# A change to a kernel

A Trainium2 kernel in raw Bass. Each change is traced through the code before it is run; then its result is given, and at the end why.

## The inputs

The reference program's inputs, by name, type and shape:

~~~text
x: float32 [8, 128, 512]
ctx_4096: float32 [8, 128, 512]
mask_BxSxS2_bk0: bool [8, 128, 128]
L0_attn_up_w: float32 [128, 512]
L0_attn_gate_w: float32 [128, 512]
L0_attn_local_point: float32 [128]
L0_attn_local_approx_output: float32 [512, 128]
L0_attn_fuse_weight: float32 [512, 128, 6]
L0_attn_discount_factor: float32 [6]
L0_attn_ffn_gate_w: float32 [1248, 512]
L0_attn_ffn_up_w: float32 [1248, 512]
L0_attn_ffn_down_w: float32 [512, 1248]
L0_xattn_position_bias: float32 [32, 128, 128]
L0_xattn_ln_weight: float32 [512]
L0_xattn_w_q: float32 [4096, 512]
L0_xattn_w_k: float32 [4096, 512]
L0_xattn_w_v: float32 [4096, 512]
L0_xattn_w_out: float32 [512, 4096]
L0_ffn_Wg: float32 [1376, 512]
L0_ffn_Wu: float32 [1376, 512]
L0_ffn_Wd: float32 [512, 1376]
L0_ffn_ag: float32 [1376]
L0_ffn_au: float32 [1376]
L0_ffn_ad: float32 [512]
~~~

## The kernel

This version passes the check below. Parts that the changes do not touch are left out, as marked.

~~~python
from contextlib import ExitStack
import concourse.bass as bass
from concourse import mybir
P = 128
F32 = mybir.dt.float32
F32R = mybir.dt.float32r
U8 = mybir.dt.uint8
U32 = mybir.dt.uint32
I32 = mybir.dt.int32
ALU = mybir.AluOpType
ACT = mybir.ActivationFunctionType
AX_X = mybir.AxisListType.X
BATCH, SEQ, D = 8, 128, 512
HALVES = 2
HB = BATCH // HALVES
N = HB * SEQ
C = D // P
TT = N // P
HEADS = 32
GH = 4
GROUPS = HEADS // GH
# ... lines 22 to 25 left out
F1 = -(-1248 // P)
F3 = -(-1376 // P)
LN_EPS = 1e-5
RMS_EPS = 1e-5
MASKED = 1e30
A1, T1 = 1 + F1, POLY + F1
AX0, TX0 = HALVES * A1, HALVES * T1
A30, T30 = AX0 + HALVES * HEADS, TX0 + HALVES * HEADS
POLY_STEPS = 3 + ORDERS
STAGE_V = 4
# ... lines 36 to 41 stand in the diff
COLS = COL_AU + F3
PEEL1, PEEL3 = 3, 4
SCANS = (GROUPS - 2) * GH
SCAN = F3 * 3 * D // SCANS
assert SCAN * SCANS == F3 * 3 * D and SCAN <= 2 * N
LOW_BITS = 0xFFF
LOOP1, LOOP3 = (F1 - 1 - PEEL1) // 2, (F3 - 1 - PEEL3) // 2
def decoder_kernel(nc, xT, ctxT, x_tok, mask, consts, ad, a1, b1, ax, bx, wv, bias, w3, out):
    with ExitStack() as ctx:
        def sb(name, shape, dt=F32):
            return ctx.enter_context(nc.sbuf_tensor(name, shape, dt))
        def two(name, shape, dt=F32):
            return [sb(f"{name}{i}", shape, dt) for i in range(2)]
        def sem(name):
            return ctx.enter_context(nc.semaphore(name))
# ... lines 57 to 60 left out
        feat_hi, feat_lo = two("feat_hi", [P, C, N], F32R), two("feat_lo", [P, C, N], F32R)
        ctx_hi, ctx_lo = two("ctx_hi", [P, C, N], F32R), two("ctx_lo", [P, C, N], F32R)
        tile_hi, tile_lo = two("tile_hi", [P, N], F32R), two("tile_lo", [P, N], F32R)
        gated = sb("gated", [P, N])
        pair0, pair1 = sb("pair0", [P, 2 * N]), sb("pair1", [P, 2 * N])
        hidden = [pair0[:, 0:N], pair0[:, N:]]
        delta, delta_kept = pair1[:, 0:N], pair1[:, N:]
# ... lines 68 to 77 stand in the diff
        mask_u8 = mask_words[:].bitcast(U8)
        mask_add = sb("mask_add", [P, BATCH, P])
        row_valid = sb("row_valid", [P, BATCH])
        row_max, neg_max = sb("row_max", [P, HB]), sb("neg_max", [P, HB])
        row_sum, row_inv = sb("row_sum", [P, HB]), sb("row_inv", [P, HB])
        resid = sb("resid", [P, HALVES * TT, D])
        normed = sb("normed", [P, TT, D])
# ... lines 85 to 88 left out
        scale, rms_scale = sb("scale", [P, TT]), sb("rms_scale", [P, TT])
        neg_mean = sb("neg_mean", [P, TT])
        exponent = sb("exponent", [P, TT])
        ident = sb("ident", [P, P])
        table_in, table_out = sb("table_in", [P, 1]), sb("table_out", [P, 1])
        bank = [ctx.enter_context(nc.psum_tensor(f"bank{i}", [P, 512], F32)) for i in range(4)]
        acc = [ctx.enter_context(nc.psum_tensor(f"acc{t}", [P, D], F32)) for t in range(TT)]
        a_dma, b_dma = [sem("a_dma0"), sem("a_dma1")], [sem("b_dma0"), sem("b_dma1")]
        gate_dma = sem("gate_dma")
        chunk_dma = [sem(f"chunk_dma{c}") for c in range(C)]
        stage_dma = sem("stage_dma")
        bias_dma = [sem("bias_dma0"), sem("bias_dma1")]
        const_dma, mask_dma, resid_dma, out_dma = sem("const_dma"), sem("mask_dma"), sem("resid_dma"), sem("out_dma")
        a_hi_ok, a_lo_ok, b_hi_ok, b_lo_ok = sem("a_hi_ok"), sem("a_lo_ok"), sem("b_hi_ok"), sem("b_lo_ok")
        stage_hi_ok, stage_lo_ok = sem("stage_hi_ok"), sem("stage_lo_ok")
        tile_hi_ok, tile_lo_ok = sem("tile_hi_ok"), sem("tile_lo_ok")
        feat_hi_ok, feat_lo_ok = sem("feat_hi_ok"), sem("feat_lo_ok")
        first_mm = sem("first_mm")
        a_used = sem("a_used")
        b_used = sem("b_used")
        score_mm, prob_t_mm, pv_mm, v_mm = sem("score_mm"), sem("prob_t_mm"), sem("pv_mm"), sem("v_mm")
        feat_mm = sem("feat_mm")
        acc_full = sem("acc_full")
        silu_ok, hidden_ok = sem("silu_ok"), sem("hidden_ok")
        poly_ok, ratio_in, ratio_ok = sem("poly_ok"), sem("ratio_in"), sem("ratio_ok")
        q_ok, k_ok, v_ok = sem("q_ok"), sem("k_ok"), sem("v_ok")
        biased_ok, masked_ok, neg_max_ok, exp_ok = sem("biased_ok"), sem("masked_ok"), sem("neg_max_ok"), sem("exp_ok")
        inv_ok, prob_ok, prob_t_ok = sem("inv_ok"), sem("prob_ok"), sem("prob_t_ok")
# ... lines 117 to 122 stand in the diff
        last_stats = sem("last_stats")
        last_moments, last_scale = sem("last_moments"), sem("last_scale")
        last_sum, last_offset, last_act_ok = sem("last_sum"), sem("last_offset"), sem("last_act_ok")
        last_ok, last_out_dma = sem("last_ok"), sem("last_out_dma")
        table_in_ok = sem("table_in_ok")
        ident_set, ident_ok = sem("ident_set"), sem("ident_ok")
        block = ctx.enter_context(nc.Block())
        def staged(k):
            return C + k
        @block.sync
        def _(sp):
            def load_a(n, par, src):
                if not isinstance(n, int) or n >= 2:
                    sp.wait_ge(a_lo_ok, n)
# ... lines 137 to 141 left out
            def load_bias(g, par, src):
                if not isinstance(g, int) or g >= 2:
                    sp.wait_ge(biased_ok, (g - 1) * GH)
                sp.dma_start(bias_sb[par][:], src).then_inc(bias_dma[par], 16)
            sp.dma_start(a_raw[0][:, 0:C * P], a1[0][:, 0:C * P]).then_inc(gate_dma, 16)
            for c in range(1, C):
                sp.dma_start(stage[:, c * N:(c + 1) * N], xT[0][:, c * N:(c + 1) * N]).then_inc(chunk_dma[c], 16)
            sp.dma_start(a_raw[0][:, C * P:], a1[0][:, C * P:]).then_inc(a_dma[0], 16)
# ... lines 150 to 170 left out
            def load_piece(k, par):
                sp.wait_ge(piece_free, k + 1)
                sp.dma_start(pair0[:, 0:SCAN] if par == 0 else pair1[:, 0:SCAN],
                             pieces[:, bass.ds(k * SCAN, SCAN)]).then_inc(piece_dma[par], 16)
# ... lines 175 to 201 left out
            for t in range(TT - 1):
                sp.wait_ge(last_act_ok, t + 1)
                sp.dma_start(out[1, t], resid[:, TT + t, :]).then_inc(last_out_dma, 16)
            sp.wait_ge(last_ok, 1)
            sp.dma_start(out[1, TT - 1][:P // 2], resid[:P // 2, 2 * TT - 1, :]).then_inc(last_out_dma, 16)
            sp.wait_ge(last_out_dma, (TT + 1) * 16)
        @block.gpsimd
        def _(pool):
            pool.memset(ident[:], 0.0).then_inc(ident_set, 1)
            pool.wait_ge(ident_set, 1)
            pool.memset(exponent[:], -0.5)
            pool.affine_select(out=ident[:], in_=ident[:], compare_op=ALU.not_equal, fill=1.0, base=0,
                               pattern=[[-1, P]], channel_multiplier=1).then_inc(ident_ok, 1)
# ... lines 215 to 217 left out
            def load_stage(k, src):
                pool.wait_ge(stage_lo_ok, k + staged(-1))
# ... lines 220 to 227 left out
            def scales(p):
                pool.wait_ge(moments_ok, p + 1)
                ins = inverse_root(scale[:], variance, LN_EPS)
                if p < 2:
                    for factor in (variance, rms_scale[:]):
# ... lines 233 to 235 left out
                        ins = pool.tensor_tensor(rms_scale[:], factor, scale[:], ALU.mult)
                    ins.then_inc(root_step, 1)
                    roots[0] += 1
                    pool.wait_ge(root_step, roots[0])
                    ins = inverse_root(rms_scale[:], rms_scale[:], RMS_EPS)
                ins.then_inc(scale_ok, 1)
            load_stage(1, xT[1])
# ... lines 243 to 248 stand in the diff
            for h in range(HALVES):
                load_stage(h * GROUPS + (STAGE_V + 1), wv[1])
                scales(1 + h)
                with pool.Fori(1, GROUPS) as i:
                    load_stage(i + (h * GROUPS + STAGE_V + 1), wv[i + 1])
                if h == 0:
                    pool.wait_ge(top_ok, 1)
                    pool.partition_all_reduce(piece_all[:, 1:2], piece_all[:, 0:1], P, bass.bass_isa.ReduceOp.max).then_inc(all_ok, 1)
                    pool.wait_ge(all_ok, 1)
                    pool.tensor_copy(low_flag[:], piece_all[:, 1:2]).then_inc(flag_ok, 1)
            def add_scaled(p, t):
                pool.wait_ge(acc_read, p * TT + t + 1)
                x = resid[:, (p % 2) * TT + t, :]
                pool.tensor_tensor(x, normed[:, t, :], x, ALU.add).then_inc(acc_sum, 1)
# ... lines 263 to 266 left out
            for t in range(TT):
                pool.wait_ge(part_ok, t + 1)
                pool.dma_start(out[0, t], resid[:, t, :]).then_inc(out_dma, 16)
            for t in range(TT - 1):
                add_scaled(5, t)
            for t in range(TT):
                pool.wait_ge(last_moments, t + 1)
                inverse_root(scale[:, t:t + 1], moments[:, t, 1:2], LN_EPS).then_inc(last_scale, 1)
            pool.wait_ge(out_dma, TT * 16)
        @block.tensor
        def _(pe):
            def passes(out_ap, w_hi, w_lo, x_hi, x_lo, start, stop):
                products = [(w_hi, x_hi)] + [(w_hi, x_lo)] * (x_lo is not None) + [(w_lo, x_hi)] * (w_lo is not None)
                for k, (w, x) in enumerate(products):
                    mm = pe.matmul(out_ap, w, x, start=start and k == 0, stop=stop and k == len(products) - 1,
                                   skip_group_check=True)
                return mm
            def project(bank_, par, which, half, x_hi=feat_hi, x_lo=feat_lo, low=True):
                for c in range(C):
                    mm = passes(bank_[:], a_hi[par][:, which, c, :], a_lo[par][:, which, c, :] if low else None,
                                x_hi[half][:, c, :], x_lo[half][:, c, :], c == 0, c == C - 1)
                return mm
            def down(m, par, part, first=False, last=False, low=True):
                pe.wait_ge(b_lo_ok, m + 1)
                pe.wait_ge(tile_lo_ok, m + 1)
                for t in range(TT):
                    if first and part > 0:
                        pe.wait_ge(acc_read, (part - 1) * TT + t + 1)
                    rows = slice(t * P, (t + 1) * P)
                    mm = passes(acc[t][:], tile_hi[par][:, rows], tile_lo[par][:, rows], b_hi[par][:],
                                b_lo[par][:] if low else None,
                                first, last)
                    if last and t < TT - 1:
                        mm.then_inc(acc_full, 1)
                mm.then_inc(b_used, 1)
            def transposes(p, c, bank_, src):
                pe.wait_ge(operand_ok, (p + 1) * TT)
# ... lines 304 to 311 stand in the diff
                mm.then_inc(v_mm, 1)
            def gate(a, par, half, done, low=True):
                pe.wait_ge(a_lo_ok, a + 2)
                pe.wait_ge(silu_ok, done)
                project(bank[0], par, 0, half, low=low).then_inc(first_mm, 1)
            def up(par, half, done, low=True):
                pe.wait_ge(hidden_ok, done)
                project(bank[1], par, 1, half, low=low).then_inc(a_used, 1)
            pe.wait_ge(ident_ok, 1)
            for h in range(HALVES):
                a0, t0, s0 = h * A1, h * T1, h * F1
# ... lines 323 to 326 left out
                if h == 0:
                    pe.wait_ge(a_lo_ok, 1)
                    for c in range(C):
                        pe.wait_ge(stage_lo_ok, c + 1)
                        mm = passes(bank[0][:], a_hi[0][:, 0, c, :], a_lo[0][:, 0, c, :],
                                    feat_hi[0][:, c, :], feat_lo[0][:, c, :], c == 0, c == C - 1)
                    mm.then_inc(first_mm, 1)
                    pe.wait_ge(a_lo_ok, 2)
                else:
                    pe.wait_ge(a_lo_ok, a0 + 2)
                    pe.wait_ge(stage_lo_ok, staged(1))
                    pe.wait_ge(silu_ok, s0)
                    project(bank[0], a0 % 2, 0, h).then_inc(first_mm, 1)
                    pe.wait_ge(hidden_ok, s0)
                project(bank[1], a0 % 2, 1, h).then_inc(a_used, 1)
                if h > 0:
                    down(t0 - 1, (t0 - 1) % 2, h - 1, last=True)
                pe.wait_ge(a_lo_ok, a0 + 3)
                pe.wait_ge(poly_ok, h * POLY_STEPS + 1)
                project(bank[0], (a0 + 1) % 2, 0, h).then_inc(first_mm, 1)
                pe.wait_ge(poly_ok, h * POLY_STEPS + 4)
                pe.wait_ge(tile_lo_ok, t0 + 1)
                project(bank[1], (a0 + 1) % 2, 1, h).then_inc(a_used, 1)
# ... lines 350 to 358 left out
            f, a, h = F1 - 1, 2 * A1 - 1, 1
            transposes(0, 0, bank[2], normed)
            gate(a, a % 2, h, s0 + f)
            transposes(0, 1, bank[3], normed)
            up(a % 2, h, s0 + f)
            pe.wait_ge(feat_lo_ok, 1)
            transposes(0, 2, bank[2], normed)
# ... lines 366 to 451 stand in the diff
                    gate(a, (A30 + h * F3 + sf) % 2, h, done, low=low)
# ... lines 453 to 466 stand in the diff
                gate(A30 + 2, A30 % 2, 0, s0 + 2, low=low)
                down(T30, T30 % 2, 4, first=True, low=low)
                up(A30 % 2, 0, s0 + 2, low=low)
                down(T30 + 1, (T30 + 1) % 2, 4, low=low)
                for f in range(3, PEEL3):
                    step3(f, f, 0)
                with pe.Fori(0, LOOP3) as i:
# ... lines 474 to 480 left out
                pe.wait_ge(feat_lo_ok, 3 * C + 1)
                transposes(3, 2, bank[2], x1)
                pe.wait_ge(feat_lo_ok, 3 * C + 2)
# ... lines 484 to 486 left out
                pe.wait_ge(feat_lo_ok, 4 * C)
# ... lines 488 to 505 left out
        def _(act):
            act.dma_start(stage[:, 0:N], xT[0][:, 0:N]).then_inc(chunk_dma[0], 16)
            act.wait_ge(table_in_ok, 1)
            act.activation(table_out[:], table_in[:], ACT.Exp)
            def split_a(n, par):
                act.wait_ge(a_dma[par], n * 8 + (16 - 8 * par))
                if not isinstance(n, int) or n >= 2:
                    act.wait_ge(a_used, n - 1)
                act.activation(a_hi[par][:].rearrange("p w c k -> p (w c k)"), a_raw[par][:], ACT.Copy).then_inc(a_hi_ok, 1)
            def split_b(m, par):
# ... lines 516 to 518 left out
                act.activation(b_hi[par][:], b_raw[par][:], ACT.Copy).then_inc(b_hi_ok, 1)
            def split_stage(k, hi):
                act.wait_ge(stage_dma, k * 16)
                act.activation(hi[:].rearrange("p c n -> p (c n)"), stage[:], ACT.Copy).then_inc(stage_hi_ok, 1)
            def tile_from(m, par, src):
                if not isinstance(m, int) or m >= 2:
                    act.wait_ge(b_used, m - 1)
                act.activation(tile_hi[par][:], src, ACT.Copy).then_inc(tile_hi_ok, 1)
            def silu(a, done, last_block, f):
                act.wait_ge(first_mm, a + 1)
                act.wait_ge(hidden_ok, done)
                if last_block:
                    act.activation(gated[:], bank[0][:], ACT.Silu, scale=const[:, bass.ds(f + COL_AG, 1)]).then_inc(silu_ok, 1)
                else:
                    act.activation(gated[:], bank[0][:], ACT.Silu).then_inc(silu_ok, 1)
            def feed(a, apar, m, mpar, done, last_block=False, f=0, split_next=True, between=None):
# ... lines 535 to 540 left out
                act.wait_ge(hidden_ok, done + 1)
                tile_from(m, mpar, hidden[mpar])
            def chunk(p, c, bank_):
                act.wait_ge(feat_mm, p * C + c + 1)
                if p < 2:
                    act.activation(feat_hi[p % 2][:, c, :], bank_[:], ACT.Copy,
                                   scale=const[:, COL_LNW + c:COL_LNW + c + 1]).then_inc(feat_hi_ok, 1)
                else:
# ... lines 549 to 555 stand in the diff
            act.wait_ge(gate_dma, 16)
            split_half_a(0)
            for c in range(C):
                act.wait_ge(chunk_dma[c], 16)
                act.activation(feat_hi[0][:, c, :], stage[:, c * N:(c + 1) * N], ACT.Copy).then_inc(stage_hi_ok, 1)
            act.wait_ge(a_dma[0], 16)
            split_half_a(1)
            act.wait_ge(const_dma, 16)
            act.wait_ge(ratio_in, 1)
            act.activation(ratio[:], ratio_log[:], ACT.Exp).then_inc(ratio_ok, 1)
            for h in range(HALVES):
                a0, t0, s0 = h * A1, h * T1, h * F1
# ... lines 568 to 572 left out
                act.wait_ge(a_used, a0 + 1)
# ... lines 574 to 583 left out
                act.wait_ge(hidden_ok, s0 + 1)
# ... lines 585 to 592 left out
            a, m, done = 2 * A1 - 1, TX0 - 1, HALVES * F1 - 1
            chunk(0, 0, bank[2])
            silu(a, done, False, 0)
            chunk(0, 1, bank[3])
            split_a(a + 1, (a + 1) % 2)
            chunk(0, 2, bank[2])
            split_b(m, m % 2)
# ... lines 600 to 605 stand in the diff
                n = g * GH + j
                if behind == 0:
                    split_stage(STAGE_V + 1, wv_hi)
                act.wait_ge(first_mm, n + (AX0 + 1))
                if behind >= 1:
                    act.wait_ge(score_mm, n)
                act.activation(q_sb[:], bank[0][:], ACT.Copy).then_inc(q_ok, 1)
                split_a(n + (AX0 + 1), (AX0 + j + 1) % 2)
# ... lines 614 to 620 stand in the diff
                    tile_from(n + (TX0 - 1), (TX0 + j - 1) % 2, bank[1][:])
                if has_values:
                    copy_values(n + (HB + 1), bank[3], 1 - gpar, j)
                if feature_part is not None:
                    chunk(feature_part, j, bank[2])
                exponentials(n)
                if j == GH - 1 and has_next:
                    act.wait_ge(v_mm, n + (HB + 1))
                    act.wait_ge(stage_dma, g * 16 + 16 * (STAGE_V + 2))
                    act.activation(wv_hi[:].rearrange("p c n -> p (c n)"), stage[:], ACT.Copy).then_inc(stage_hi_ok, 1)
            def copy_probs(n, behind=2):
                act.wait_ge(prob_t_mm, n)
                if behind >= 2:
                    act.wait_ge(pv_mm, n - 1)
                act.activation(prob_t[:], bank[2][:], ACT.Copy).then_inc(prob_t_ok, 1)
            def exponentials(n):
                act.wait_ge(neg_max_ok, n + 1)
# ... lines 638 to 644 stand in the diff
                head(0, j, 0, behind=min(j, 2))
            with act.Fori(0, (GROUPS - 2) // 2) as i:
                for e in (1, 2):
                    for j in range(GH):
                        head(i * 2 + e, j, e % 2)
            for j in range(GH):
                head(GROUPS - 1, j, 1, feature_part=1)
# ... lines 652 to 659 left out
            s0 = HALVES * F1
# ... lines 661 to 667 left out
            act.wait_ge(pv_mm, HN)
            tile_from(T30 - 1, (T30 - 1) % 2, bank[3][:])
            split_b(T30, T30 % 2)
            act.wait_ge(hidden_ok, s0 + 1)
# ... lines 672 to 687 left out
            act.wait_ge(hidden_ok, s0 + f + 1)
# ... lines 689 to 697 left out
            for t in range(TT - 1):
                act.wait_ge(last_offset, t + 1)
                x = resid[:, TT + t, :]
                act.activation(x, x, ACT.Identity, scale=scale[:, t:t + 1], bias=neg_mean[:, t:t + 1]).then_inc(last_act_ok, 1)
# ... lines 702 to 704 left out
        def _(dve):
            def low(out_ap, whole, high):
# ... lines 707 to 782 left out
            def normalise(p, k):
# ... lines 784 to 793 left out
                if p < 2:
                    after_steps()
                    for t in range(TT):
                        dve.tensor_scalar(normed[:, t, :], resid[:, (p % 2) * TT + t, :], rms_scale[:, t:t + 1], None,
                                          ALU.mult).then_inc(operand_ok, 1)
            dve.memset(table_in[:], 0.0).then_inc(table_in_ok, 1)
            def split_half_a(which):
                dve.wait_ge(a_hi_ok, which + 1)
                low(a_lo[0][:, which].rearrange("p c k -> p (c k)"), a_raw[0][:, which * C * P:(which + 1) * C * P],
                    a_hi[0][:, which].rearrange("p c k -> p (c k)").bitcast(F32)).then_inc(a_lo_ok, 1)
            split_half_a(0)
            for c in range(C):
                dve.wait_ge(stage_hi_ok, c + 1)
                low(feat_lo[0][:, c, :], stage[:, c * N:(c + 1) * N], feat_hi[0][:, c, :].bitcast(F32)).then_inc(stage_lo_ok, 1)
# ... lines 808 to 812 left out
            for h in range(HALVES):
                a0, t0, s0, p0 = h * A1, h * T1, h * F1, h * POLY_STEPS
# ... lines 815 to 818 left out
                dve.wait_ge(first_mm, a0 + 1)
                dve.tensor_scalar(delta, bank[0][:], const[:, COL_POINT:COL_POINT + 1], None, ALU.subtract).then_inc(poly_ok, 1)
                dve.wait_ge(poly_ok, p0 + 1)
                dve.tensor_tensor(delta_kept, delta, delta, ALU.mult).then_inc(poly_ok, 1)
                dve.wait_ge(poly_ok, p0 + 2)
                dve.scalar_tensor_tensor(out=delta_kept, in0=delta_kept, scalar=THD ** 2, in1=delta,
                                         op0=ALU.is_le, op1=ALU.mult).then_inc(poly_ok, 1)
                if h == 0:
                    dve.wait_ge(ratio_ok, 1)
                dve.wait_ge(a_used, a0 + 1)
                if h > 0:
                    dve.wait_ge(tile_lo_ok, t0)
                tile_rest(t0, t0 % 2, bank[1][:])
                dve.scalar_tensor_tensor(out=hidden[(t0 + 1) % 2], in0=bank[1][:], scalar=ratio[:, 0:1], in1=delta,
                                         op0=ALU.mult, op1=ALU.mult).then_inc(poly_ok, 1)
# ... lines 834 to 836 left out
                for m in range(1, POLY):
                    if m + 1 < POLY:
                        dve.wait_ge(poly_ok, p0 + 3 + m)
                        dve.wait_ge(tile_lo_ok, t0 + m)
                        dve.scalar_tensor_tensor(out=hidden[(t0 + m + 1) % 2], in0=hidden[(t0 + m) % 2],
                                                 scalar=ratio[:, m:m + 1], in1=(delta if m < KEEP_ORDER else delta_kept),
                                                 op0=ALU.mult, op1=ALU.mult).then_inc(poly_ok, 1)
# ... lines 844 to 847 left out
                product(a0 + 1, s0, t0 + POLY, (t0 + POLY) % 2, False, 0)
                split_b(t0 + POLY, (t0 + POLY) % 2)
                dve.wait_ge(hidden_ok, s0 + 1)
                tile_rest(t0 + POLY, (t0 + POLY) % 2, hidden[(t0 + POLY) % 2])
                if h == 0:
                    step1(1, 1, after=lambda: split_stage(1, feat_hi[1], feat_lo[1]))
                    step1(2, 2, after=lambda: split_stage(2, ctx_hi[0], ctx_lo[0]))
# ... lines 855 to 860 stand in the diff
                    step1(2, 2, before=lambda: normalise(0, 0))
                with dve.Fori(0, LOOP1) as i:
# ... lines 863 to 868 stand in the diff
            chunk(0, 1, bank[3])
            split_a(a + 1, (a + 1) % 2)
            product(a, done, m, m % 2, False, 0)
            chunk(0, 2, bank[2])
            split_b(m, m % 2)
            dve.wait_ge(hidden_ok, done + 1)
            tile_rest(m, m % 2, hidden[m % 2])
            chunk(0, 3, bank[3])
            def head(g, j, gpar, half, behind=2, feature_part=None, has_next=True, past_half=None, before=None):
                n = g * GH + j
                if behind == 0:
                    split_stage(STAGE_V + 1, wv_hi, wv_lo)
                if behind >= 1:
                    divide(n, half if past_half is None else past_half)
                split_a(n + (AX0 + 1), (AX0 + j + 1) % 2)
                if behind >= 1:
                    split_b(n + (TX0 - 1), (TX0 + j - 1) % 2)
                if before is not None:
                    before()
                dve.wait_ge(score_mm, n + 1)
                dve.wait_ge(bias_dma[gpar], g * 8 + (16 - 8 * gpar))
                dve.tensor_tensor(score[:], bank[0][:].rearrange("p (b k) -> p b k", b=HB),
                                  bias_sb[gpar][:, j * SEQ:(j + 1) * SEQ].unsqueeze(1).broadcast_to([P, HB, SEQ]),
                                  ALU.add).then_inc(biased_ok, 1)
                dve.wait_ge(mask_ok, 2)
                dve.wait_ge(biased_ok, n + 1)
                for b in range(HB):
                    ins = dve.tensor_tensor_reduce(score[:, b, :], score[:, b, :], mask_add[:, half * HB + b, :], 1.0, -3e38,
                                                   ALU.add, ALU.max, row_max[:, b:b + 1])
                ins.then_inc(masked_ok, 1)
                dve.wait_ge(masked_ok, n + 1)
                dve.tensor_scalar(neg_max[:], row_max[:], -1.0, None, ALU.mult).then_inc(neg_max_ok, 1)
                if behind >= 1:
                    tile_rest(n + (TX0 - 1), (TX0 + j - 1) % 2, bank[1][:])
                if feature_part is not None:
                    chunk(feature_part, j, bank[2])
                if j == GH - 1 and has_next:
                    split_stage(g + (STAGE_V + 2), wv_hi, wv_lo)
            def look_at(k, par):
                dve.wait_ge(piece_dma[par], k * 8 + (16 - 8 * par))
                dve.tensor_scalar(piece[par], piece[par], LOW_BITS, None, ALU.bitwise_and).then_inc(piece_bits, 1)
                dve.wait_ge(piece_bits, k + 1)
                dve.tensor_reduce(piece_top[:, bass.ds(k, 1)], piece[par], AX_X, ALU.max).then_inc(piece_free, 1)
            def divide(n, half):
                dve.wait_ge(exp_ok, n)
                dve.reciprocal(row_inv[:], row_sum[:]).then_inc(inv_ok, 1)
# ... lines 915 to 921 stand in the diff
            for j in range(GH):
                head(0, j, 0, 0, behind=min(j, 2), before=ends.get(j))
            with dve.Fori(0, (GROUPS - 2) // 2) as i:
                for e in (1, 2):
                    for j in range(GH):
                        head(i * 2 + e, j, e % 2, 0,
                             before=lambda: look_at(i * (2 * GH) + ((e - 1) * GH + j), j % 2))
            dve.wait_ge(piece_free, SCANS + 2)
            dve.tensor_reduce(piece_all[:, 0:1], piece_top[:], AX_X, ALU.max).then_inc(top_ok, 1)
# ... lines 931 to 944 left out
            s0 = HALVES * F1
# ... lines 946 to 954 left out
            dve.wait_ge(hidden_ok, s0 + 1)
# ... lines 956 to 970 left out
            dve.wait_ge(hidden_ok, s0 + f + 1)
# ... lines 972 to 980 left out
            last = TT - 1
            for t in range(TT):
# ... lines 983 to 986 left out
                dve.tensor_tensor(normed[:, t, :], acc[t][:], ad_sb[:], ALU.mult).then_inc(acc_read, 1)
            x = resid[:, TT + last, :]
            dve.wait_ge(acc_read, 6 * TT)
            dve.tensor_tensor(x, normed[:, last, :], x, ALU.add).then_inc(last_sum, 1)
            def measured(t):
# ... lines 992 to 995 left out
                dve.bn_stats(stats[:, t, :], resid[:, TT + t, :]).then_inc(last_stats, 1)
                dve.wait_ge(last_stats, t + 1)
                dve.bn_aggr(moments[:, t, :], stats[:, t, :]).then_inc(last_moments, 1)
            def offset(t):
                dve.wait_ge(last_scale, t + 1)
                dve.scalar_tensor_tensor(out=neg_mean[:, t:t + 1], in0=moments[:, t, 0:1], scalar=-1.0,
                                         in1=scale[:, t:t + 1], op0=ALU.mult, op1=ALU.mult).then_inc(last_offset, 1)
# ... lines 1003 to 1007 left out
            dve.tensor_scalar(x, x, moments[:, last, 0:1], scale[:, last:TT], ALU.subtract, ALU.mult).then_inc(last_ok, 1)
# ... lines 1009 to 1013 left out
def kernel(**inputs):
# ... lines 1015 to 1018 left out
    def feature_major(x):
        return x.reshape(HALVES, N, C, P).transpose(0, 3, 2, 1).reshape(HALVES, P, C * N)
# ... lines 1021 to 1023 left out
    def out_maps(w, tiles):
        w = np.concatenate([w.T, np.zeros((tiles * P - w.shape[1], D), w.dtype)])
        return w.reshape(tiles, P, D)
    def columns(v, tiles):
        v = np.concatenate([v, np.zeros(tiles * P - v.shape[0], v.dtype)])
        return v.reshape(tiles, P).T
    def pair(w0, w1, tiles):
        return np.concatenate([in_maps(w0, tiles), in_maps(w1, tiles)], axis=2)
# ... lines 1032 to 1038 stand in the diff
            columns(g["L0_attn_local_point"], 1), columns(g["L0_xattn_ln_weight"], C),
            np.broadcast_to(g["L0_attn_discount_factor"], (P, ORDERS)),
            columns(g["L0_ffn_ag"], F3), columns(g["L0_ffn_au"], F3)], axis=1),
        "ad": np.broadcast_to(g["L0_ffn_ad"], (P, D)),
        "a1": np.concatenate([pair(g["L0_attn_gate_w"], g["L0_attn_up_w"], 1),
                              pair(g["L0_attn_ffn_gate_w"], g["L0_attn_ffn_up_w"], F1)]),
        "b1": np.concatenate([out_maps(g["L0_attn_local_approx_output"], 1)]
                             + [out_maps(g["L0_attn_fuse_weight"][:, :, m], 1) for m in range(ORDERS)]
# ... lines 1047 to 1058 left out
~~~

## The check

Each version is built for the chip and then run in the instruction-level simulator with its race detector on. The run must end, and the outputs must be finite and agree with the reference within bounds. A version can fail by a data race, a semaphore race, a deadlock, NaN or inf, wrong values, a read of memory that it has not written, or a refusal by the build. The simulator fills memory that was never written with NaN and refuses most reads of bytes that still belong to an earlier tile. The race detector takes semaphore waits and drains, with what follows from them, as order. Queue order serves between TensorE's matmuls and transposes, except in the row-tile case below; on another engine it does not order a compute instruction's write after an earlier compute instruction's read, whatever the distance. It also counts as data races, when nothing orders them, two engines on one PSUM bank and 32-partition quadrant, reads included; two matmuls from different row tiles of one tiling mode into one bank and quadrant; and two Pool instructions in which different Q7 cores both read or both write the same 16 partitions, the cores being counted from each operand's start partition. A wait on an engine's compute instruction covers its earlier compute instructions. Most reads of SBUF or PSUM bytes last written under another tensor's name are refused, padding included.

## Change 1, to the kernel above

~~~diff
--- before.py
+++ after.py
@@ -36,6 +36,7 @@
 LAST_A, LAST_T = A30 + HALVES * F3 - 1, T30 + HALVES * F3 - 1
 HN = HALVES * HEADS
 PART_END = [T1 - 1, TX0 - 1, TX0 + HEADS - 1, T30 - 1, T30 + F3 - 1, LAST_T]
+FEW = P // HB
 COL_POINT, COL_LNW, COL_DISC = 0, 1, 1 + C
 COL_AG = COL_DISC + ORDERS
 COL_AU = COL_AG + F3
@@ -68,10 +69,12 @@
         piece = [pair0[:, 0:SCAN].bitcast(I32), pair1[:, 0:SCAN].bitcast(I32)]
         piece_top, piece_all = sb("piece_top", [P, SCANS]), sb("piece_all", [P, 2])
         low_flag = sb("low_flag", [P, 1], I32)
+        value_rows = sb("value_rows", [P, HB])
+        many, keys_flag = sb("many", [P, BATCH + 2]), sb("keys_flag", [P, 1], I32)
         ratio_log, ratio = sb("ratio_log", [P, ORDERS]), sb("ratio", [P, ORDERS])
         q_sb, k_sb = sb("q_sb", [P, N]), sb("k_sb", [P, N])
         v_sb = two("v_sb", [P, HB, GH * P])
-        score, prob = sb("score", [P, HB, P]), sb("prob", [P, HB, P])
+        score, prob = sb("score", [P, HB, P]), sb("prob", [P, N])
         prob_t = sb("prob_t", [P, HB * P])
         bias_sb = two("bias_sb", [P, GH * P])
         mask_words = sb("mask_words", [P, BATCH, SEQ // 4], U32)
@@ -117,6 +120,8 @@
         mask_ok = sem("mask_ok")
         acc_read, acc_sum, moments_ok, scale_ok = sem("acc_read"), sem("acc_sum"), sem("moments_ok"), sem("scale_ok")
         ln_step, operand_ok, part_ok = sem("ln_step"), sem("operand_ok"), sem("part_ok")
+        rows_in, value_rows_ok = sem("rows_in"), sem("value_rows_ok")
+        many_ok, keys_flag_ok = sem("many_ok"), sem("keys_flag_ok")
         piece_dma = [sem("piece_dma0"), sem("piece_dma1")]
         piece_free, piece_bits, top_ok, all_ok, flag_ok = sem("piece_free"), sem("piece_bits"), sem("top_ok"), sem("all_ok"), sem("flag_ok")
         root_step = sem("root_step")
@@ -243,6 +248,11 @@
             for h in range(HALVES):
                 pool.dma_start(resid[:, h * TT:(h + 1) * TT, :], x_tok[h]).then_inc(resid_dma, 16)
             load_stage(2, ctxT[0])
+            pool.wait_ge(many_ok, 2)
+            pool.partition_all_reduce(many[:, BATCH + 1:BATCH + 2], many[:, BATCH:BATCH + 1], P,
+                                      bass.bass_isa.ReduceOp.max).then_inc(many_ok, 1)
+            pool.wait_ge(many_ok, 3)
+            pool.tensor_copy(keys_flag[:], many[:, BATCH + 1:BATCH + 2]).then_inc(keys_flag_ok, 1)
             load_stage(3, ctxT[1])
             load_stage(STAGE_V, wv[0])
             scales(0)
@@ -304,8 +314,8 @@
                 for t in range(TT):
                     mm = pe.transpose(bank_[:, t * P:(t + 1) * P], src[:, t, c * P:(c + 1) * P], ident[:])
                 mm.then_inc(feat_mm, 1)
-            def values(bank_, b, half):
-                cols = slice(b * P, (b + 1) * P)
+            def values(bank_, b, half, few):
+                cols = slice(N - P, N) if few else slice(b, N, HB)
                 for c in range(C):
                     mm = passes(bank_[:], ctx_hi[half][:, c, cols], ctx_lo[half][:, c, cols],
                                 wv_hi[:, c, :], wv_lo[:, c, :], c == 0, c == C - 1)
@@ -366,86 +376,113 @@
             down(TX0 - 2, (TX0 - 2) % 2, h)
             pe.wait_ge(feat_lo_ok, 2)
             transposes(0, 3, bank[3], normed)
-            pe.wait_ge(stage_lo_ok, staged(STAGE_V))
-            for b in range(HB):
-                pe.wait_ge(feat_lo_ok, C - 1 + b % 2)
-                if b >= 2:
-                    pe.wait_ge(v_ok, b - 1)
-                values(bank[2 + b % 2], b, 0)
-            def head(g, j, gpar, half, next_half, behind=2, feature_part=None, features_done=0,
-                     part=2, out_first=False, out_last=False):
-                n, apar = g * GH + j, (AX0 + j) % 2
-                pe.wait_ge(a_lo_ok, n + (AX0 + 2))
-                if behind >= 1:
-                    pe.wait_ge(biased_ok, n)
-                else:
-                    pe.wait_ge(silu_ok, HALVES * F1)
-                project(bank[0], apar, 0, half).then_inc(first_mm, 1)
-                if behind >= 2:
-                    pe.wait_ge(tile_lo_ok, n + (TX0 - 1))
-                elif behind == 1:
-                    pe.wait_ge(k_ok, n)
-                else:
-                    pe.wait_ge(hidden_ok, HALVES * F1)
-                project(bank[1], apar, 1, half, ctx_hi, ctx_lo).then_inc(a_used, 1)
-                if behind == 0:
-                    down(TX0 - 1, (TX0 - 1) % 2, 1, last=True)
-                if behind >= 1:
-                    if features_done:
-                        pe.wait_ge(feat_lo_ok, features_done)
-                    turn_probs(n, bank[2], behind)
-                if next_half is not None:
-                    pe.wait_ge(stage_lo_ok, g + staged(STAGE_V + 1))
-                    pe.wait_ge(v_ok, n + HB)
-                    values(bank[3], j, next_half)
-                pe.wait_ge(q_ok, n + 1)
-                pe.wait_ge(k_ok, n + 1)
+            def attention(few):
+                pe.wait_ge(stage_lo_ok, staged(STAGE_V))
                 for b in range(HB):
-                    cols = slice(b * SEQ, (b + 1) * SEQ)
-                    mm = pe.matmul(bank[0][:, cols], q_sb[:, cols], k_sb[:, cols], start=True, stop=True)
-                mm.then_inc(score_mm, 1)
-                if behind >= 1:
-                    weigh_values(n, j, gpar, bank[1])
-                if feature_part is not None:
-                    transposes(feature_part, j, bank[2], normed if feature_part < 2 else resid[:, 0:TT, :])
-                if behind >= 2:
-                    down(n + (TX0 - 2), (TX0 + j) % 2, part, first=out_first, last=out_last)
-            def turn_probs(n, bank_, behind=2):
-                pe.wait_ge(prob_ok, n)
-                if behind >= 2:
-                    pe.wait_ge(prob_t_ok, n - 1)
-                else:
-                    pe.wait_ge(v_ok, HB)
-                for b in range(HB):
-                    mm = pe.transpose(bank_[:, b * SEQ:(b + 1) * SEQ], prob[:, b, :], ident[:])
-                mm.then_inc(prob_t_mm, 1)
-            def weigh_values(n, j, gpar, bank_):
-                pe.wait_ge(prob_t_ok, n)
-                pe.wait_ge(v_ok, n + ((HB - j) if j else 0))
-                vpar, hh = (gpar, j - 1) if j else (1 - gpar, GH - 1)
-                for b in range(HB):
-                    mm = pe.matmul(bank_[:, b * SEQ:(b + 1) * SEQ], v_sb[vpar][:, b, hh * P:(hh + 1) * P],
-                                   prob_t[:, b * SEQ:(b + 1) * SEQ], start=True, stop=True)
-                mm.then_inc(pv_mm, 1)
-            pe.wait_ge(feat_lo_ok, C)
-            for j in range(GH):
-                head(0, j, 0, 0, 0, behind=min(j, 2), out_first=(j == 2))
-            with pe.Fori(0, (GROUPS - 2) // 2) as i:
-                for e in (1, 2):
-                    for j in range(GH):
-                        head(i * 2 + e, j, e % 2, 0, 0)
-            for j in range(GH):
-                head(GROUPS - 1, j, 1, 0, 1, feature_part=1, features_done=C + j)
-            pe.wait_ge(feat_lo_ok, 2 * C)
-            for j in range(GH):
-                head(GROUPS, j, 0, 1, 1, part=2 + (j >= 2), out_first=(j == 2), out_last=(j == 1),
-                     features_done=2 * C if j == 0 else 0)
-            with pe.Fori(0, (GROUPS - 2) // 2) as i:
-                for e in (1, 2):
-                    for j in range(GH):
-                        head(i * 2 + (GROUPS + e), j, e % 2, 1, 1, part=3)
-            for j in range(GH):
-                head(2 * GROUPS - 1, j, 1, 1, None, part=3, feature_part=2, features_done=2 * C + j)
+                    pe.wait_ge(feat_lo_ok, C - 1 + b % 2)
+                    if few and b >= 2:
+                        pe.wait_ge(v_mm, b)
+                        pe.sem_inc(v_mm, 1)
+                        continue
+                    if b >= 2:
+                        pe.wait_ge(v_ok, b - 1)
+                    values(bank[2 + b % 2], b, 0, few)
+                def head(g, j, gpar, half, next_half, behind=2, feature_part=None, features_done=0,
+                         part=2, out_first=False, out_last=False):
+                    n, apar = g * GH + j, (AX0 + j) % 2
+                    pe.wait_ge(a_lo_ok, n + (AX0 + 2))
+                    if behind >= 1:
+                        pe.wait_ge(biased_ok, n)
+                    else:
+                        pe.wait_ge(silu_ok, HALVES * F1)
+                    project(bank[0], apar, 0, half).then_inc(first_mm, 1)
+                    if behind >= 2:
+                        pe.wait_ge(tile_lo_ok, n + (TX0 - 1))
+                    elif behind == 1:
+                        pe.wait_ge(k_ok, n)
+                    else:
+                        pe.wait_ge(hidden_ok, HALVES * F1)
+                    project(bank[1], apar, 1, half, ctx_hi, ctx_lo).then_inc(a_used, 1)
+                    if behind == 0:
+                        down(TX0 - 1, (TX0 - 1) % 2, 1, last=True)
+                    if behind >= 1:
+                        if features_done:
+                            pe.wait_ge(feat_lo_ok, features_done)
+                        turn_probs(n, bank[2], behind)
+                    if next_half is not None:
+                        pe.wait_ge(stage_lo_ok, g + staged(STAGE_V + 1))
+                        pe.wait_ge(v_ok, n + HB)
+                        if few and j > 0:
+                            pe.wait_ge(v_mm, n + HB)
+                            pe.sem_inc(v_mm, 1)
+                        else:
+                            values(bank[3], j, next_half, few)
+                    pe.wait_ge(q_ok, n + 1)
+                    pe.wait_ge(k_ok, n + 1)
+                    for b in range(HB):
+                        keys = slice((b + 1) * SEQ - (FEW if few else SEQ), (b + 1) * SEQ)
+                        mm = pe.matmul(bank[0][:, keys], q_sb[:, b * SEQ:(b + 1) * SEQ], k_sb[:, keys], start=True, stop=True)
+                    mm.then_inc(score_mm, 1)
+                    if behind >= 1:
+                        weigh_values(n, j, gpar, bank[1])
+                    if feature_part is not None:
+                        transposes(feature_part, j, bank[2], normed if feature_part < 2 else resid[:, 0:TT, :])
+                    if behind >= 2:
+                        down(n + (TX0 - 2), (TX0 + j) % 2, part, first=out_first, last=out_last)
+                def turn_probs(n, bank_, behind=2):
+                    pe.wait_ge(prob_ok, n)
+                    if behind >= 2:
+                        pe.wait_ge(prob_t_ok, n - 1)
+                    else:
+                        pe.wait_ge(v_ok, HB)
+                    if few:
+                        mm = pe.transpose(bank_[:, 0:P], prob[:, N - P:], ident[:])
+                    else:
+                        for b in range(HB):
+                            mm = pe.transpose(bank_[:, b * SEQ:(b + 1) * SEQ], prob[:, b:N:HB], ident[:])
+                    mm.then_inc(prob_t_mm, 1)
+                def weigh_values(n, j, gpar, bank_):
+                    pe.wait_ge(prob_t_ok, n)
+                    pe.wait_ge(v_ok, n + ((HB - j) if j else 0))
+                    vpar, hh = (gpar, j - 1) if j else (1 - gpar, GH - 1)
+                    for b in range(HB):
+                        turned = prob_t[:, 0:SEQ] if few else prob_t[:, b * SEQ:(b + 1) * SEQ]
+                        mm = pe.matmul(bank_[:, b * SEQ:(b + 1) * SEQ], v_sb[vpar][:, b, hh * P:(hh + 1) * P], turned,
+                                       start=True, stop=True)
+                    mm.then_inc(pv_mm, 1)
+                pe.wait_ge(feat_lo_ok, C)
+                for j in range(GH):
+                    head(0, j, 0, 0, 0, behind=min(j, 2), out_first=(j == 2))
+                with pe.Fori(0, (GROUPS - 2) // 2) as i:
+                    for e in (1, 2):
+                        for j in range(GH):
+                            head(i * 2 + e, j, e % 2, 0, 0)
+                for j in range(GH):
+                    head(GROUPS - 1, j, 1, 0, 1, feature_part=1, features_done=C + j)
+                pe.wait_ge(feat_lo_ok, 2 * C)
+                for j in range(GH):
+                    head(GROUPS, j, 0, 1, 1, part=2 + (j >= 2), out_first=(j == 2), out_last=(j == 1),
+                         features_done=2 * C if j == 0 else 0)
+                with pe.Fori(0, (GROUPS - 2) // 2) as i:
+                    for e in (1, 2):
+                        for j in range(GH):
+                            head(i * 2 + (GROUPS + e), j, e % 2, 1, 1, part=3)
+                for j in range(GH):
+                    head(2 * GROUPS - 1, j, 1, 1, None, part=3, feature_part=2, features_done=2 * C + j)
+                pe.wait_ge(feat_lo_ok, 3 * C)
+                pe.wait_ge(biased_ok, HN)
+                gate(A30, A30 % 2, 0, HALVES * F1)
+                turn_probs(HN, bank[2])
+                pe.wait_ge(tile_lo_ok, T30 - 1)
+                up(A30 % 2, 0, HALVES * F1)
+                weigh_values(HN, 0, 0, bank[3])
+                down(T30 - 2, T30 % 2, 3)
+            pe.wait_ge(keys_flag_ok, 1)
+            many_keys = pe.value_load(keys_flag[0:1, 0:1], min_val=0, max_val=1)
+            with pe.If(many_keys > 0):
+                attention(False)
+            with pe.Else():
+                attention(True)
             def last_block(low):
                 def step3(f, sf, h, first=False):
                     a, t, done = f + (A30 + h * F3), f + (T30 + h * F3 - 1), f + (HALVES * F1 + h * F3)
@@ -453,14 +490,6 @@
                     up((A30 + h * F3 + sf) % 2, h, done, low=low)
                     down(t, (T30 + h * F3 - 1 + sf) % 2, 4 + h, first=first, low=low)
                 s0 = HALVES * F1
-                pe.wait_ge(feat_lo_ok, 3 * C)
-                pe.wait_ge(biased_ok, HN)
-                gate(A30, A30 % 2, 0, s0, low=low)
-                turn_probs(HN, bank[2])
-                pe.wait_ge(tile_lo_ok, T30 - 1)
-                up(A30 % 2, 0, s0, low=low)
-                weigh_values(HN, 0, 0, bank[3])
-                down(T30 - 2, T30 % 2, 3)
                 gate(A30 + 1, (A30 + 1) % 2, 0, s0 + 1, low=low)
                 down(T30 - 1, (T30 - 1) % 2, 3, last=True)
                 up((A30 + 1) % 2, 0, s0 + 1, low=low)
@@ -549,7 +578,7 @@
                     act.activation(feat_hi[p % 2][:, c, :], bank_[:], ACT.Copy).then_inc(feat_hi_ok, 1)
             def copy_values(count, bank_, vpar, b):
                 act.wait_ge(v_mm, count)
-                act.activation(v_sb[vpar][:, b, :], bank_[:], ACT.Copy).then_inc(v_ok, 1)
+                act.activation(v_sb[vpar][:, b, :], bank_[:], ACT.Copy, scale=value_rows[:, b:b + 1]).then_inc(v_ok, 1)
             def split_half_a(which):
                 act.activation(a_hi[0][:, which].rearrange("p c k -> p (c k)"), a_raw[0][:, which * C * P:(which + 1) * C * P],
                                ACT.Copy).then_inc(a_hi_ok, 1)
@@ -600,6 +629,7 @@
             act.wait_ge(hidden_ok, done + 1)
             tile_from(m, m % 2, hidden[m % 2])
             chunk(0, 3, bank[3])
+            act.wait_ge(value_rows_ok, 1)
             for b in range(HB):
                 copy_values(b + 1, bank[2 + b % 2], 0, b)
             def head(g, j, gpar, behind=2, feature_part=None, has_values=True, has_next=True):
@@ -614,7 +644,8 @@
                 if behind >= 1:
                     split_b(n + (TX0 - 1), (TX0 + j - 1) % 2)
                 act.wait_ge(a_used, n + (AX0 + 1))
-                act.activation(k_sb[:], bank[1][:], ACT.Copy).then_inc(k_ok, 1)
+                act.activation(k_sb[:].rearrange("p (b k) -> p b k", b=HB),
+                               bank[1][:].rearrange("p (k b) -> p b k", b=HB), ACT.Copy).then_inc(k_ok, 1)
                 if behind >= 1:
                     copy_probs(n, behind)
                     act.wait_ge(pv_mm, n)
@@ -638,7 +669,7 @@
                 if not isinstance(n, int) or n >= 1:
                     act.wait_ge(prob_t_mm, n)
                 for b in range(HB):
-                    e = act.activation(prob[:, b, :], score[:, b, :], ACT.Exp, bias=neg_max[:, b:b + 1],
+                    e = act.activation(prob[:, b:N:HB], score[:, b, :], ACT.Exp, bias=neg_max[:, b:b + 1],
                                        accum_out=row_sum[:, b:b + 1])
                 e.then_inc(exp_ok, 1)
             for j in range(GH):
@@ -855,6 +886,9 @@
                     dve.wait_ge(mask_dma, 32)
                     dve.tensor_scalar(mask_add[:], mask_u8, 1.0, MASKED, ALU.subtract, ALU.mult).then_inc(mask_ok, 1)
                     dve.tensor_reduce(row_valid[:], mask_u8, AX_X, ALU.max).then_inc(mask_ok, 1)
+                    dve.tensor_reduce(many[:, 0:BATCH], mask_u8[:, :, 0:SEQ - FEW], AX_X, ALU.max).then_inc(many_ok, 1)
+                    dve.wait_ge(many_ok, 1)
+                    dve.tensor_reduce(many[:, BATCH:BATCH + 1], many[:, 0:BATCH], AX_X, ALU.max).then_inc(many_ok, 1)
                     dve.wait_ge(resid_dma, 32)
                 else:
                     step1(1, 1, before=lambda: variances(0), after=lambda: split_stage(STAGE_V, wv_hi, wv_lo))
@@ -863,6 +897,13 @@
                     for j in range(2):
                         step1(i * 2 + (PEEL1 + j), PEEL1 + j)
                 if h == 0:
+                    dve.wait_ge(ident_ok, 1)
+                    dve.tensor_reduce(value_rows[:], ident[:].rearrange("p (k b) -> p b k", b=HB), AX_X,
+                                      ALU.max).then_inc(rows_in, 1)
+                    dve.wait_ge(rows_in, 1)
+                    dve.wait_ge(many_ok, 3)
+                    dve.tensor_scalar(value_rows[:], value_rows[:], many[:, BATCH + 1:BATCH + 2], None,
+                                      ALU.max).then_inc(value_rows_ok, 1)
                     step1(F1 - 1, F1 - 1, after=lambda: split_stage(3, ctx_hi[1], ctx_lo[1]))
             a, m, done = 2 * A1 - 1, TX0 - 1, HALVES * F1 - 1
             chunk(0, 0, bank[2])
@@ -915,7 +956,8 @@
                 dve.wait_ge(inv_ok, n * 2 - 1)
                 dve.tensor_tensor(row_inv[:], row_inv[:], row_valid[:, half * HB:(half + 1) * HB], ALU.mult).then_inc(inv_ok, 1)
                 dve.wait_ge(inv_ok, n * 2)
-                dve.tensor_tensor(prob[:], prob[:], row_inv[:].unsqueeze(2).broadcast_to([P, HB, SEQ]), ALU.mult).then_inc(prob_ok, 1)
+                by_key = prob[:].rearrange("p (k b) -> p k b", b=HB)
+                dve.tensor_tensor(by_key, by_key, row_inv[:].unsqueeze(1).broadcast_to([P, SEQ, HB]), ALU.mult).then_inc(prob_ok, 1)
             dve.wait_ge(tile_lo_ok, TX0)
             dve.sem_inc(piece_free, 2)
             ends = {1: lambda: residual(1), 2: lambda: variances(1), 3: lambda: normalise(1, 1)}
@@ -1032,7 +1074,7 @@
     wv = g["L0_xattn_w_v"].reshape(GROUPS, GH * P, C, P).transpose(0, 3, 2, 1).reshape(GROUPS, P, C * GH * P)
     arrays = {
         "xT": feature_major(g["x"]),
-        "ctxT": feature_major(g["ctx_4096"]),
+        "ctxT": feature_major(g["ctx_4096"].reshape(HALVES, HB, SEQ, D).transpose(0, 2, 1, 3)),
         "x_tok": g["x"].reshape(HALVES, TT, P, D).transpose(0, 2, 1, 3),
         "mask": np.ascontiguousarray(g["mask_BxSxS2_bk0"].transpose(1, 0, 2)).view(np.uint32),
         "consts": np.concatenate([
~~~

### Trace

1. Hunks in order.
- `FEW = P // HB` = 32.
- New SBUF `value_rows` [128,4], `many` [128,10], `keys_flag`; `prob` becomes [128,512].
- New semaphores `rows_in`, `value_rows_ok`, `many_ok`, `keys_flag_ok`.
- Pool: all-reduce of `many[:, 8]` into `many[:, 9]`, copied to `keys_flag`.
- PE `values`: columns `b:N:HB`, or 384:512 when `few`.
- PE attention duplicated under `If`/`Else`; `few` replaces some `values` by `sem_inc(v_mm)`, narrows scores and transposes; the tail block moves in from `last_block`, without `low=low`.
- ACT `copy_values` gains a scale; wait on `value_rows_ok`; `k_sb` copy permutes; Exp writes `prob[:, b:N:HB]`.
- DVE: two reduces into `many`; `value_rows` from `ident`; `divide` in key-major layout.
- Host: `ctxT` column order becomes key*4+b.

2. `many_ok`. DVE increments to 1, waits 1, increments to 2. Pool waits 2, increments to 3, waits 3. DVE waits 3 before reading `many[:, 9]`. Each value has one producer. Columns 0:8, 8 and 9 are all written before their reads. `mask_u8` is covered by `mask_dma` 32, `ident` by `ident_ok`, the in-place op by `rows_in`. Cycle through Pool? Pool reaches `many_ok` 2 after `load_stage(2)`, which DVE consumes before the reduces; `load_stage(3)` follows and DVE needs it only at `step1(F1 - 1)`. No cycle.

3. Which branch runs? `many` is 1 if any mask byte among keys 0..95 is set. The inputs are not given, so both branches are traced. The change is built for masks with only the last 32 keys valid, which makes `few` the likely case.

4. Layout, `many` = 1. `value_rows` is all 1. `values` column k*4+b gives row k of batch b. `k_sb` returns to (b k). `prob[:, b:N:HB]` transposed gives [key, query] for batch b. `row_inv` broadcast over k matches. Values agree with the old code. The semaphore structure equals the passing one, apart from the tail block in step 9.

5. Layout, `few`. Context columns 384..511 give row r = (k-96)*4+b'. `value_rows[p,b]` = 1 iff p%4 == b, so `v_sb[:, b]` keeps batch b's rows. `prob[:, 384:]` transposed has the same row order. The product picks b' = b. Score columns outside `keys` keep the q projection in `bank[0]`, finite, and `mask_add` = -1e30 removes them; fully masked rows are zeroed by `row_valid`. `copy_probs` reads all of `bank[2]`, whose columns 128:512 hold earlier `values` or transposes, written under that name. Arithmetic holds.

6. `v_mm` in `few`, prologue. b=0,1 increment to 1, 2 on matmul completion. b=2: `pe.wait_ge(v_mm, 2)`, `sem_inc` to 3; b=3: wait 3, increment to 4. The Trainium skill, "PSUM — Partial Sum Buffer", warns that a sequencer increment is no completion signal; here the preceding wait supplies completion. ACT copies bank 2, 3, 2, 3; both banks hold the same values. The dropped `v_ok` waits only guarded rewrites that no longer occur. Next write of `bank[3]` (n=0) waits `v_ok` 4; `turn_probs(1)` waits `v_ok` HB. Closed.

7. `v_mm` in heads. n=0: waits `v_ok` 4, `values` makes 5. n=1: waits `v_ok` 5, `v_mm` 5, makes 6. n=4 (j=0): waits `v_ok` 8, rewrites `bank[3]`, makes 9. Last with values, n=59: makes 64. ACT waits n+5 each time. The `wv_hi` rewrite at j=3 waits `v_mm` n+5, which chains back to the j=0 matmul. Counts match.

8. Which orderings came from the skipped matmuls? Each `v_mm` increment is now issued at the point where PE's sequencer passes, not after completion of everything earlier in the PE queue.
- `v_mm` n+5 formerly implied completion of `turn_probs(n)` and both projections of head n. ACT's uses are `copy_values` (reads `bank[3]`, writes `v_sb[1 - gpar][:, j]`) and the `wv_hi` rewrite.
- Write of `v_sb[1-gpar][:, j]` against `weigh_values` reads: in head n with j=0, `weigh_values` reads `v_sb[1-gpar]`, head slot 3, all b. ACT waits `pv_mm` n just before `tile_from` and `copy_values`, so the read is complete. For n=0 nothing has read `v_sb[1]`. Closed by `act.wait_ge(pv_mm, n)`.
- DVE `split_stage` writes `wv_lo` after `stage_hi_ok` (its body is left out); ACT's chain covers the j=0 matmul.
- `bank[2]` in feature heads n=28..31: `transposes` follows `weigh_values`, which waits `prob_t_ok` n, so ACT's read is done; `turn_probs` waits `features_done`. Unchanged.
- Score matmul into `bank[0]` waits `q_ok` n+1. Unchanged.
- A semaphore question remains: `sem_inc` to n+5 against ACT's pending wait. PE has waited `v_ok` n+4, which ACT raises after its wait for n+4, so only one increment can meet the wait for n+5. In the prologue, increment 3 is not preceded by a `v_ok` wait; ACT's waits for 1..4 are thresholds on a chain ordered by PE's own waits, each value reached by one determined increment. Increments 1 and 2 are both matmul-attached, in order.

9. Moved tail. `gate(A30, ...)` and `up` now run with `low=True`, reading `a_lo`. `gate` waits `a_lo_ok` A30+2 in either mode, and the default was one of the two old modes. Is `a_lo` for A30 written? DVE head n=63 calls `split_a(63 + AX0 + 1)` = A30 as AX0+64 = A30, inside `head`, regardless of `low_flag`. Written. The waits `feat_lo_ok` 12, `biased_ok` 64, `tile_lo_ok` T30-1 moved with the block. `weigh_values(HN, 0, 0, bank[3])` waits `v_ok` 64, covering ACT's last read of `bank[3]`. The `flag_ok` wait before `last_block` is left out; it only moves later.

10. Legality and space. Strided stationary operands `ctx_hi[..., b:N:HB]` (step 4) and strided transpose input are element steps within a partition; the Trainium skill, "SBUF — State Buffer", allows later dims as element steps. ACT reading PSUM permuted with fp32 output is legal. `Copy` with a pointer scale onto PSUM input appears in `chunk`, and its operand `value_rows` is in SBUF. The Pool all-reduce and copy use full 128-partition operands from partition 0, separated by the wait on 3. SBUF grows by 60 bytes per partition before padding; the total cannot be formed from the printed lines. `Fori` inside `If` needs registers; the Trainium skill does not say how many are available.

11. `keys_flag` read by `pe.value_load` after `keys_flag_ok` 1; written once. PE waits there while ACT and DVE need nothing further from PE to let Pool set it.

12. Weighing. No fault follows from the printed lines in either branch. The riskiest new access is ACT's repeated read of `bank[3]` on a sequencer increment, closed by `pe.wait_ge(v_mm, n + HB)` before `sem_inc`, with the rewrite closed by `pe.wait_ge(v_ok, n + HB)`. Residual risks are the detector's view of the prologue increments and build limits. The forecast is a pass.

Verdict before the run: it passes the check (chance of passing: 66 in 100).

### Result

The version passed the check.

## Why change 1 passed

A near version failed with a semaphore race:

~~~text
SemaphoreRace: Activation (I-8101) waits for semaphore $132 v_mm >= 1, which can be met by PE (I-4400) (incremented it to 1) and also by PE (I-4415) (incremented it to 3): on hardware the wait may pass after either.
~~~

From that version to this one:

~~~diff
--- before.py
+++ after.py
@@ -382,4 +382,5 @@
                     pe.wait_ge(feat_lo_ok, C - 1 + b % 2)
                     if few and b >= 2:
+                        pe.wait_ge(v_mm, b)
                         pe.sem_inc(v_mm, 1)
                         continue
@@ -413,4 +414,5 @@
                         pe.wait_ge(v_ok, n + HB)
                         if few and j > 0:
+                            pe.wait_ge(v_mm, n + HB)
                             pe.sem_inc(v_mm, 1)
                         else:
~~~

The weak place is `v_mm` on the `few` path, where skipped `values` calls become `pe.sem_inc(v_mm, 1)`. The Trainium skill, "PSUM — Partial Sum Buffer", states that a sequencer-side increment can fire once earlier matmuls are dispatched, not completed; an increment attached to the matmul, or put on a drain, marks completion. The message applies the same rule.

In the near version the prologue issued `values` for b=0 and b=1, each ending in `mm.then_inc(v_mm, 1)`, then a bare `sem_inc` for b=2. The wait `v_mm >= 1` is likely the first `copy_values(b + 1, bank[2 + b % 2], 0, b)`. I-4400 (to 1) is likely the b=0 matmul, I-4415 (to 3) likely that `sem_inc`. Landing first, it would let ACT read `bank[2]` while PE still writes it.

`pe.wait_ge(v_mm, b)` closes this: the increment to 3 follows value 2, so both matmul groups are complete; the increment to 4 follows 3. In the heads, `pe.wait_ge(v_mm, n + HB)` does likewise: n=1 waits 5 and makes 6. There `pe.wait_ge(v_ok, n + HB)` already implies that value, so the second wait is likely redundant (not run). The kernel before change 1 shows no `sem_inc` on `v_mm` in its printed lines; the one increment there is matmul-attached. The pass is a simulator result only.

On a chip. No chip run of this version is shown, and a pass in the simulator leaves that open.

The trace in hindsight. Step 6 decided it: "the preceding wait supplies completion", naming `pe.wait_ge(v_mm, 2)`. Step 12 ranked the head wait as the key line; the near run failed on the prologue wait instead.

In step 8, "ACT waits `pv_mm` n just before `tile_from` and `copy_values`" holds as the closing line for `v_sb[1-gpar][:, j]` at j=0. Its sentence "Each `v_mm` increment is now issued at the point where PE's sequencer passes" is too wide: increments 1 and 2 and those of the j=0 heads stay attached to matmuls, and only the skipped trips use `sem_inc`.

Step 8 rested on the left-out DVE `split_stage`, step 9 on the unprinted `flag_ok` wait, step 3 guessed the branch. The result settles the doubts on space, registers and the prologue increments; the near message suggests `few` is examined.

To carry over. Where a branch skips a matmul and replaces its `then_inc` by a sequencer `sem_inc` on the same semaphore, check that the `sem_inc` is ordered after each wait for a lower count, or after the increments which that wait counts (a wait on the previous count before the `sem_inc`, or one implying it, does this), starting with the first skipped trip.
